# A change to a kernel

A Trainium2 kernel in Tile for eight cores. Each change is traced through the code before it is run; then its result is given, and at the end why.

## The reference

~~~python
import numpy as np
import jax
import jax.numpy as jnp
def _softmax(x, axis=-1):
    return jax.nn.softmax(x, axis=axis)
def _gelu(x):
    return jax.nn.gelu(x, approximate=True)
def _silu(x):
    return jax.nn.silu(x)
def _sigmoid(x):
    return jax.nn.sigmoid(x)
def _layernorm(x, axis=-1, eps=1e-05):
    m = jnp.mean(x, axis=axis, keepdims=True)
    v = jnp.var(x, axis=axis, keepdims=True)
    return (x - m) / jnp.sqrt(v + eps)
def _scatter_add(tgt, idx, src, axis=0):
    return tgt.at[idx].add(src)
def _segment_sum(src, seg, n):
    return jax.ops.segment_sum(src, seg, n)
kernel_name = 'mk_adaln_d1_jaxref_r8_571bf2'
def setup_float32(seed: int=0):
    np.random.seed(seed)
    _w = jnp.asarray
    def _L0_attn_setup():
        import jax, jax.numpy as jnp
        import numpy as np
        ROPE_THETA = 10000.0
        def rope(t, rot_dim):
            S = t.shape[-2]
            half = rot_dim // 2
            inv_freq = 1.0 / ROPE_THETA ** (jnp.arange(0, rot_dim, 2, dtype=jnp.float32) / rot_dim)
            freqs = jnp.arange(S, dtype=jnp.float32)[:, None] * inv_freq[None, :]
            freqs = jnp.repeat(freqs, 2, axis=-1)
            cos, sin = (jnp.cos(freqs), jnp.sin(freqs))
            t_rot, t_pass = (t[..., :rot_dim], t[..., rot_dim:])
            x = t_rot.reshape(*t_rot.shape[:-1], half, 2)
            rh = jnp.stack([-x[..., 1], x[..., 0]], axis=-1).reshape(t_rot.shape)
            t_rot = t_rot * cos + rh * sin
            return jnp.concatenate([t_rot, t_pass], axis=-1)
        def feature_map(x):
            norm = jnp.sqrt(jnp.sum(x * x, axis=-1, keepdims=True))
            return x / jnp.maximum(norm, 1e-12)
        key = jax.random.key(0)
        kx, kwi, kwo = jax.random.split(key, 3)
        B, S, D = (8, 512, 256)
        scale = 0.02
        return {'X': jax.random.normal(kx, (B, S, D), dtype=jnp.float32), 'W_in': jax.random.normal(kwi, (3 * D, D), dtype=jnp.float32) * scale, 'b_in': jnp.zeros((3 * D,), dtype=jnp.float32), 'W_out': jax.random.normal(kwo, (D, D), dtype=jnp.float32) * scale, 'b_out': jnp.zeros((D,), dtype=jnp.float32)}
    _L0_attn_in = _L0_attn_setup()
    def _L0_ffn_setup():
        import jax, jax.numpy as jnp
        import numpy as np
        E = 8
        H = 256
        F = 704
        TOPK = 2
        key = jax.random.key(0)
        ks = jax.random.split(key, 5)
        std = 0.02
        x = jax.random.normal(ks[0], (4, 256, H), dtype=jnp.float32)
        router_w = jax.random.normal(ks[1], (E, H), dtype=jnp.float32) * std
        Wg = jax.random.normal(ks[2], (E, F, H), dtype=jnp.float32) * std
        Wu = jax.random.normal(ks[3], (E, F, H), dtype=jnp.float32) * std
        Wd = jax.random.normal(ks[4], (E, H, F), dtype=jnp.float32) * std
        return {'x': x, 'router_w': router_w, 'Wg': Wg, 'Wu': Wu, 'Wd': Wd}
    _L0_ffn_in = _L0_ffn_setup()
    _L0_c = _w((lambda *s: np.random.randn(*s).astype(np.float32) * 0.05)(4, 256))
    _L0_wmod = _w((lambda *s: np.random.randn(*s).astype(np.float32) * 0.05)(256, 6 * 256) * 256 ** (-0.5))
    _d = {'L0_attn_X': _L0_attn_in['X'], 'L0_attn_W_in': _L0_attn_in['W_in'], 'L0_attn_b_in': _L0_attn_in['b_in'], 'L0_attn_W_out': _L0_attn_in['W_out'], 'L0_attn_b_out': _L0_attn_in['b_out'], 'L0_ffn_router_w': _L0_ffn_in['router_w'], 'L0_ffn_Wg': _L0_ffn_in['Wg'], 'L0_ffn_Wu': _L0_ffn_in['Wu'], 'L0_ffn_Wd': _L0_ffn_in['Wd'], 'L0_c': _L0_c, 'L0_wmod': _L0_wmod}
    _x0 = _d['L0_attn_X']
    _d['L0_attn_X'] = jax.random.normal(jax.random.fold_in(jax.random.key(0), 1), (4, 256, 256), dtype=_x0.dtype)
    del _x0
    return _d
def reference_float32(L0_attn_X, L0_attn_W_in, L0_attn_b_in, L0_attn_W_out, L0_attn_b_out, L0_ffn_router_w, L0_ffn_Wg, L0_ffn_Wu, L0_ffn_Wd, L0_c, L0_wmod):
    def _L0_attn_ref(X, W_in, b_in, W_out, b_out):
        import jax, jax.numpy as jnp
        import numpy as np
        ROPE_THETA = 10000.0
        def rope(t, rot_dim):
            S = t.shape[-2]
            half = rot_dim // 2
            inv_freq = 1.0 / ROPE_THETA ** (jnp.arange(0, rot_dim, 2, dtype=jnp.float32) / rot_dim)
            freqs = jnp.arange(S, dtype=jnp.float32)[:, None] * inv_freq[None, :]
            freqs = jnp.repeat(freqs, 2, axis=-1)
            cos, sin = (jnp.cos(freqs), jnp.sin(freqs))
            t_rot, t_pass = (t[..., :rot_dim], t[..., rot_dim:])
            x = t_rot.reshape(*t_rot.shape[:-1], half, 2)
            rh = jnp.stack([-x[..., 1], x[..., 0]], axis=-1).reshape(t_rot.shape)
            t_rot = t_rot * cos + rh * sin
            return jnp.concatenate([t_rot, t_pass], axis=-1)
        def feature_map(x):
            norm = jnp.sqrt(jnp.sum(x * x, axis=-1, keepdims=True))
            return x / jnp.maximum(norm, 1e-12)
        D = X.shape[-1]
        QKV = jnp.einsum('bsd,ed->bse', X, W_in) + b_in
        Q, K, V = jnp.split(QKV, 3, axis=-1)
        rot_dim = D // 2
        Q = rope(Q, rot_dim)
        K = rope(K, rot_dim)
        A = jnp.sum(feature_map(K) * V, axis=-2)
        Y = A[:, None, :] * Q
        Y = jnp.einsum('bsd,ed->bse', Y, W_out) + b_out
        return Y + X
    def _L0_ffn_ref(x, router_w, Wg, Wu, Wd):
        import jax, jax.numpy as jnp
        import numpy as np
        E = 8
        H = 256
        F = 704
        TOPK = 2
        orig_shape = x.shape
        xt = x.reshape(-1, orig_shape[-1])
        logits = xt @ router_w.T
        probs = jax.nn.softmax(logits, axis=-1)
        topk_w, topk_idx = jax.lax.top_k(probs, TOPK)
        topk_w = topk_w / jnp.sum(topk_w, axis=-1, keepdims=True)
        onehot = jax.nn.one_hot(topk_idx, E, dtype=topk_w.dtype)
        comb = jnp.einsum('tk,tke->te', topk_w, onehot)
        out = jnp.zeros_like(xt)
        for e in range(E):
            gate = jax.nn.silu(xt @ Wg[e].T)
            up = xt @ Wu[e].T
            out = out + gate * up @ Wd[e].T * comb[:, e:e + 1]
        return out.reshape(orig_shape)
    x = L0_attn_X
    mod = (_silu(L0_c) @ L0_wmod).reshape(L0_c.shape[0], 6, 1, -1)
    sa, ca, ga, sb, cb, gb = (mod[:, 0], mod[:, 1], mod[:, 2], mod[:, 3], mod[:, 4], mod[:, 5])
    ga = (2 * (ga >= 0) - 1) * jnp.maximum(jnp.abs(ga), 0.25)
    gb = (2 * (gb >= 0) - 1) * jnp.maximum(jnp.abs(gb), 0.25)
    h = _layernorm(x, axis=-1) * (1 + ca) + sa
    x = x + ga * _L0_attn_ref(h, L0_attn_W_in, L0_attn_b_in, L0_attn_W_out, L0_attn_b_out)
    h = _layernorm(x, axis=-1) * (1 + cb) + sb
    x = x + gb * _L0_ffn_ref(h, L0_ffn_router_w, L0_ffn_Wg, L0_ffn_Wu, L0_ffn_Wd)
    return x
_drawn_inputs = setup_float32
def setup_float32(seed=0):
    import zlib
    import numpy as np
    out = dict(_drawn_inputs(seed))
    spreads = {'L0_attn_b_in': (0.0, 0.66), 'L0_attn_b_out': (0.0, 0.348)}
    factors = {'L0_attn_W_in': 3.551,
     'L0_attn_W_out': 3.371,
     'L0_ffn_router_w': 8.0,
     'L0_ffn_Wg': 8.0,
     'L0_ffn_Wu': 8.0,
     'L0_ffn_Wd': 8.0}
    for name, (base, spread) in spreads.items():
        noise = np.random.default_rng([zlib.crc32(name.encode()), seed]).standard_normal(out[name].shape)
        drawn = base * np.exp(spread * noise) if base else spread * noise
        out[name] = jnp.asarray(drawn.astype(out[name].dtype))
    for name, factor in factors.items():
        out[name] = (out[name] * factor).astype(out[name].dtype)
    return out
def setup_inputs():
    return {k: jnp.asarray(v).astype(jnp.bfloat16) for k, v in setup_float32(0).items()}
def reference(**inputs):
    out = reference_float32(**{k: v.astype(jnp.float32) for k, v in inputs.items()})
    return jax.tree.map(lambda v: v.astype(jnp.bfloat16), out)
~~~

## The kernel

This version passes the check below.

~~~python
import numpy as np
import concourse.bass as bass
from concourse import mybir
from concourse.replica_groups import get_cc_xor_peer_info
BF = mybir.dt.bfloat16
FH = mybir.dt.float16
F32 = mybir.dt.float32
ACTF = mybir.ActivationFunctionType
ALU = mybir.AluOpType
AX = ("core_a", "core_b")
def input_shard_spec():
    return {
        "L0_attn_X": (AX, None, None),
        "L0_c": (AX, None),
        "L0_ffn_Wg": ("hbm", None, None),
        "L0_ffn_Wu": ("hbm", None, None),
        "L0_ffn_Wd": ("hbm", None, None),
    }
def _tables():
    inv = 1.0 / 10000.0 ** (np.arange(0, 128, 2, dtype=np.float64) / 128.0)
    fr = np.repeat(np.arange(256, dtype=np.float64)[:, None] * inv[None, :], 2, axis=1)
    sign = np.tile([-1.0, 1.0], 64)[None, :]
    cos, sin = np.cos(fr), np.sin(fr) * sign
    tok = lambda t: t.reshape(2, 128, 128).transpose(1, 0, 2).reshape(128, 256)
    cat = np.concatenate([np.eye(128), tok(cos), tok(sin), cos.T, sin.T], axis=1)
    return cat.astype(np.float16)
def kernel(tc, ins, outs):
    nc = tc.nc
    out = outs[0]
    X, C = ins["L0_attn_X"], ins["L0_c"]
    W_in, b_in = ins["L0_attn_W_in"], ins["L0_attn_b_in"]
    W_out, b_out = ins["L0_attn_W_out"], ins["L0_attn_b_out"]
    RW, Wg, Wu, Wd, WM = (ins["L0_ffn_router_w"], ins["L0_ffn_Wg"], ins["L0_ffn_Wu"],
                          ins["L0_ffn_Wd"], ins["L0_wmod"])
    V, S, G, T = nc.vector, nc.scalar, nc.gpsimd, nc.tensor
    tables = nc.inline_tensor(_tables(), name="const_tables")
    ET = mybir.EngineType
    with (
        tc.sbuf_pool(name="sb", bufs=1) as sb,
        tc.sbuf_pool(name="wk", bufs=3) as wk,
        tc.psum_pool(name="ps", bufs=8) as psp,
        tc.manual_schedule(engines={ET.PE, ET.Activation, ET.DVE, ET.Pool, ET.SP}),
    ):
        def ps(shape, dt=F32, name="ps"):
            return psp.tile(shape, dt, name=name, tag="ps")
        def swap(ap):
            return bass.AP(ap.tensor, ap.offset + 1, [*list(ap.ap)[:-1], [2, ap.shape[-1] // 2], [-1, 2]])
        x = sb.tile([128, 2, 256], BF, name="x")
        nc.sync.dma_start(out=x[:], in_=X[0].rearrange("(a p) d -> p a d", p=128))
        winT = sb.tile([128, 2, 768], BF, name="winT")
        nc.sync.dma_start(out=winT[:], in_=W_in[:, :], transpose=True)
        wmA = sb.tile([128, 2, 768], BF, name="wmA")
        wmB = sb.tile([128, 2, 768], BF, name="wmB")
        WMr = WM.rearrange("(k p) n -> p k n", p=128)
        S.dma_start(out=wmA[:], in_=WMr[:, :, 0:768])
        ccol = sb.tile([128, 2], BF, name="ccol")
        bocol = sb.tile([128, 2], BF, name="bocol")
        brow = sb.tile([1, 768], BF, name="brow")
        rw = sb.tile([8, 256], BF, name="rw")
        with nc.allow_non_contiguous_dma(reason="256 element vectors"):
            G.dma_start(out=ccol[:], in_=C[0].rearrange("(k p) -> p k", p=128))
            G.dma_start(out=brow[:], in_=b_in[:].rearrange("(o n) -> o n", o=1))
            G.dma_start(out=bocol[:], in_=b_out[:].rearrange("(k p) -> p k", p=128))
        tab = sb.tile([128, 1152], FH, name="tab")
        S.dma_start(out=tab[:], in_=tables[:, :])
        woutT = sb.tile([128, 2, 256], BF, name="woutT")
        nc.sync.dma_start(out=woutT[:], in_=W_out[:, :], transpose=True)
        wgT, wuT, wdT = [], [], []
        for p in range(2):
            for (lst, W, nm) in ((wgT, Wg, "wg"), (wuT, Wu, "wu")):
                t = sb.tile([128, 2, 1408], BF, name=f"{nm}T{p}")
                nc.sync.dma_start(out=t[:], in_=W[2 * p:2 * p + 2].rearrange("e f d -> (e f) d"),
                                  transpose=True)
                lst.append(t)
                if nm == "wg" and p == 0:
                    nc.sync.dma_start(out=wmB[:], in_=WMr[:, :, 768:1536])
            for q in range(2):
                e = 2 * p + q
                t = sb.tile([128, 6, 256], BF, name=f"wdT{e}")
                src = Wd[e]
                src = bass.AP(src.tensor, src.offset - 64 * q, [[704, 256], [1, 768]])
                nc.sync.dma_start(out=t[:], in_=src, transpose=True)
                wdT.append(t)
        ident = tab[:, 0:128]
        ones = sb.tile([128, 128], FH, name="ones")
        V.memset(ones[:], 1.0)
        onesr = sb.tile([1, 256], FH, name="onesr")
        V.memset(onesr[:], 1.0)
        mhalf = sb.tile([128, 2], F32, name="mhalf")
        V.memset(mhalf[:], -0.5)
        recvs = [sb.tile([128, 8, 128], F32, name=f"recv{a}") for a in range(2)]
        recv = [r[:].bitcast(BF) for r in recvs]
        V.memset(recvs[0][:], 0.0)
        two = lambda t: t.rearrange("p (i two) -> p i two", two=2)
        bqs = sb.tile([1, 128], BF, name="bqs")
        wqs = sb.tile([128, 2, 128], BF, name="wqs")
        G.tensor_copy(two(bqs[:]), swap(brow[:, 0:128]))
        for k in range(2):
            G.tensor_copy(two(wqs[:, k]), swap(winT[:, k, 0:128]))
        junk_ps = ps([128, 512], name="junk_ps")
        def warm(n, cols=512):
            for _ in range(n):
                T.matmul(junk_ps[:, 0:cols], ones[:],
                         ones[:].unsqueeze(1).to_broadcast([128, cols // 128, 128]), start=True, stop=True)
        warm(8)
        kps = ps([128, 2, 256], name="kps")
        vps = ps([128, 2, 256], name="vps")
        q1_ps = ps([128, 2, 256], name="q1")
        q2_ps = ps([128, 256], name="q2")
        for t, c0 in ((kps, 256), (vps, 512)):
            T.matmul(t[:], onesr[:, 0:128], brow[:, c0:c0 + 256].unsqueeze(1).to_broadcast([1, 2, 256]),
                     start=True, stop=False)
        T.matmul(q1_ps[:, 0], brow[:, 0:128], onesr[:], start=True, stop=False)
        T.matmul(q1_ps[:, 1], bqs[:], onesr[:], start=False, stop=False)
        T.matmul(q2_ps[:], brow[:, 128:256], onesr[:], start=True, stop=False)
        sf = sb.tile([128, 2], F32, name="sf")
        S.activation(sf[:], ccol[:], ACTF.Silu)
        shl = sb.tile([128, 2, 2], FH, name="shl")
        S.copy(shl[:, :, 0], sf[:])
        st1 = sb.tile([128, 2, 6], F32, name="st1")
        mv1 = sb.tile([128, 2, 2], F32, name="mv1")
        rs1 = sb.tile([128, 2], F32, name="rs1")
        for a in range(2):
            V.bn_stats(st1[:, a], x[:, a])
        for a in range(2):
            V.bn_aggr(mv1[:, a], st1[:, a])
        V.tensor_scalar(rs1[:], mv1[:, :, 1], 1e-5, None, ALU.add)
        G.tensor_tensor(rs1[:], rs1[:], mhalf[:], ALU.pow)
        pid = G.partition_id()
        G.dma_start(out=rw[0:4], in_=RW[bass.ds((pid % 2) * 4, 4), :])
        G.dma_start(out=rw[4:8], in_=RW[bass.ds(4 - (pid % 2) * 4, 4), :])
        G.memset(recvs[1][:], 0.0)
        V.tensor_tensor(shl[:, :, 1], sf[:], shl[:, :, 0], ALU.subtract)
        def mod_cols(w, p_):
            for j in range(6):
                for k in range(2):
                    for h in range(2):
                        T.matmul(p_[:, j:j + 1], w[:, k, j * 128:(j + 1) * 128], shl[:, k, h:h + 1],
                                 start=(j + k + h == 0), stop=(j == 5 and k + h == 2))
        def clamp(src, name):
            mag = sb.tile([128, 2], F32, name=name + "mag")
            sg = sb.tile([128, 2], F32, name=name + "sg")
            V.tensor_scalar(mag[:], src, 0.25, None, ALU.max)
            V.tensor_scalar(sg[:], src, -1.0, 0.25, ALU.mult, ALU.max)
            V.tensor_tensor(mag[:], mag[:], sg[:], ALU.max)
            V.tensor_scalar(sg[:], src, 0.0, 2.0, ALU.is_ge, ALU.mult)
            V.scalar_tensor_tensor(mag[:], sg[:], -1.0, mag[:], ALU.add, ALU.mult)
            return mag
        mcA_ps = ps([128, 6], name="mcA")
        mod_cols(wmA, mcA_ps)
        warm(1, 256)
        xh = sb.tile([128, 2, 256], FH, name="xh")
        mc1 = sb.tile([128, 6], F32, name="mc1")
        S.copy(mc1[:], mcA_ps[:])
        for a in range(2):
            V.tensor_scalar(xh[:, a], x[:, a], mv1[:, a, 0:1], rs1[:, a:a + 1], ALU.subtract, ALU.mult)
        V.tensor_scalar(mc1[:, 2:4], mc1[:, 2:4], 1.0, None, ALU.add)
        trs = [ps([128, 256], FH, name=f"tr1{k}") for k in range(2)]
        for a in range(2):
            for k in range(2):
                T.transpose(trs[k][:, a * 128:(a + 1) * 128], xh[:, a, k * 128:(k + 1) * 128], ident)
        hT = sb.tile([128, 2, 256], FH, name="hT")
        V.tensor_scalar(hT[:, 0], trs[0][:], mc1[:, 2:3], mc1[:, 0:1], ALU.mult, ALU.add)
        S.activation(hT[:, 1], trs[1][:], ACTF.Identity, bias=mc1[:, 1:2], scale=mc1[:, 3:4])
        for t, c0 in ((kps, 256), (vps, 512)):
            for k in range(2):
                for a in range(2):
                    T.matmul(t[:, a], hT[:, k, a * 128:(a + 1) * 128], winT[:, k, c0:c0 + 256],
                             start=False, stop=(k == 1 and a == 1))
        for k in range(2):
            T.matmul(q1_ps[:, 0], winT[:, k, 0:128], hT[:, k], start=False, stop=False)
            T.matmul(q1_ps[:, 1], wqs[:, k], hT[:, k], start=False, stop=(k == 1))
        for k in range(2):
            T.matmul(q2_ps[:], winT[:, k, 128:256], hT[:, k], start=False, stop=(k == 1))
        ga = clamp(mc1[:, 4:6], "ga")
        gabo = sb.tile([128, 2], F32, name="gabo")
        V.tensor_tensor(gabo[:], ga[:], bocol[:], ALU.mult)
        dg = sb.tile([128, 2, 128], FH, name="dg")
        dgb = sb.tile([128, 2, 128], FH, name="dgb")
        for k in range(2):
            V.tensor_scalar(dg[:, k], ident, ga[:, k:k + 1], None, ALU.mult)
        for k in range(2):
            S.activation(dgb[:, k], ident, ACTF.Copy, scale=gabo[:, k:k + 1])
        gr_ps = ps([128, 256], name="gr_ps")
        T.matmul(gr_ps[:], ones[:], dg[:].rearrange("p k d -> p (k d)"), start=True, stop=True)
        x2s = [ps([128, 256], name=f"x2{a}") for a in range(2)]
        for a in range(2):
            T.matmul(x2s[a][:], ident, x[:, a], start=True, stop=False)
            T.matmul(x2s[a][:], ones[:], dgb[:].rearrange("p k d -> p (k d)"), start=False, stop=False)
            for k in range(2):
                T.matmul(x2s[a][:, k * 128:(k + 1) * 128], hT[:, k, a * 128:(a + 1) * 128], dg[:, k],
                         start=False, stop=False)
        n2 = sb.tile([128, 2], F32, name="n2")
        junk = sb.tile([128, 2, 256], FH, name="junk")
        prod = sb.tile([128, 2, 256], FH, name="prod")
        t1 = sb.tile([128, 2, 128], FH, name="t1")
        t2 = sb.tile([128, 2, 128], FH, name="t2")
        kt = sb.tile([128, 2, 256], FH, name="kt")
        vt = sb.tile([128, 2, 256], FH, name="vt")
        cosK = tab[:, 128:384].rearrange("p (a d) -> p a d", a=2)
        sinK = tab[:, 384:640].rearrange("p (a i two) -> p a i two", a=2, two=2)
        grow = sb.tile([128, 256], FH, name="grow")
        S.copy(kt[:], kps[:])
        for a in range(2):
            S.activation(junk[:, a], kt[:, a], ACTF.Square, accum_out=n2[:, a:a + 1])
        S.copy(vt[:], vps[:])
        V.tensor_tensor(t1[:], kt[:, :, 0:128], cosK, ALU.mult)
        V.tensor_tensor(t2[:].rearrange("p a (i two) -> p a i two", two=2), swap(kt[:, :, 0:128]), sinK, ALU.mult)
        V.tensor_tensor(kt[:, :, 0:128], t1[:], t2[:], ALU.add)
        rnf = sb.tile([128, 2], F32, name="rnf")
        V.tensor_scalar(rnf[:], n2[:], 1e-24, None, ALU.max)
        G.tensor_tensor(rnf[:], rnf[:], mhalf[:], ALU.pow)
        V.tensor_copy(grow[:], gr_ps[:])
        V.tensor_tensor(prod[:], kt[:], vt[:], ALU.mult)
        rn = sb.tile([128, 2, 2], BF, name="rn")
        V.tensor_copy(rn[:, 0], rnf[:])
        V.tensor_tensor(rn[:, 1], rnf[:], rn[:, 0], ALU.subtract)
        A_ps = ps([128, 2], name="A")
        for d in (1, 0):
            for h in range(2):
                for a in range(2):
                    T.matmul(A_ps[:, d:d + 1], prod[:, a, d * 128:(d + 1) * 128], rn[:, h, a:a + 1],
                             start=(d == 1 and h + a == 0), stop=(d == 0 and h + a == 2))
        mcB_ps = ps([128, 6], name="mcB")
        mod_cols(wmB, mcB_ps)
        wog = sb.tile([128, 2, 256], FH, name="wog")
        V.tensor_tensor(wog[:], woutT[:], grow[:].unsqueeze(1).to_broadcast([128, 2, 256]), ALU.mult)
        qT = sb.tile([128, 2, 256], FH, name="qT")
        qs = sb.tile([128, 2, 256], FH, name="qs")
        S.copy(qs[:], q1_ps[:])
        S.copy(qT[:, 1], q2_ps[:])
        V.tensor_tensor(qs[:], qs[:], tab[:, 640:1152].rearrange("p (a d) -> p a d", a=2), ALU.mult)
        A_sb = sb.tile([128, 2], F32, name="A_sb")
        V.tensor_copy(A_sb[:], A_ps[:])
        wa = sb.tile([128, 2, 256], FH, name="wa")
        S.activation(wa[:, 1], wog[:, 1], ACTF.Copy, scale=A_sb[:, 1:2])
        V.tensor_scalar(wa[:, 0], wog[:, 0], A_sb[:, 0:1], None, ALU.mult)
        V.tensor_tensor(qT[:, 0], qs[:, 0], qs[:, 1], ALU.add)
        warm(2)
        for a in range(2):
            for k in (1, 0):
                T.matmul(x2s[a][:], qT[:, k, a * 128:(a + 1) * 128], wa[:, k],
                         start=False, stop=(k == 0))
        mc2 = sb.tile([128, 6], F32, name="mc2")
        S.copy(mc2[:], mcB_ps[:])
        rT_ps = ps([128, 2, 8], name="rT")
        for k in range(2):
            T.matmul(rT_ps[:, k], rw[:, k * 128:(k + 1) * 128], tab[0:8, 0:8], start=(k == 0), stop=(k == 1))
        rT = sb.tile([128, 2, 8], BF, name="rT_s")
        S.copy(rT[:], rT_ps[:])
        st2 = sb.tile([128, 2, 6], F32, name="st2")
        mv2 = sb.tile([128, 2, 2], F32, name="mv2")
        rs2 = sb.tile([128, 2], F32, name="rs2")
        nm2 = sb.tile([128, 2], F32, name="nm2")
        for a in range(2):
            V.bn_stats(st2[:, a], x2s[a][:])
        for a in range(2):
            V.bn_aggr(mv2[:, a], st2[:, a])
        V.tensor_scalar(rs2[:], mv2[:, :, 1], 1e-5, None, ALU.add)
        G.tensor_tensor(rs2[:], rs2[:], mhalf[:], ALU.pow)
        V.tensor_scalar(mc2[:, 2:4], mc2[:, 2:4], 1.0, None, ALU.add)
        gb = clamp(mc2[:, 4:6], "gb")
        rgb = sb.tile([128, 2], F32, name="rgb")
        V.reciprocal(rgb[:], gb[:])
        V.scalar_tensor_tensor(nm2[:], mv2[:, :, 0], -1.0, rs2[:], ALU.mult, ALU.mult)
        xhi = sb.tile([128, 2, 256], FH, name="xhi")
        S.activation(xhi[:, 1], x2s[1][:], ACTF.Identity, bias=nm2[:, 1:2], scale=rs2[:, 1:2])
        V.tensor_scalar(xhi[:, 0], x2s[0][:], mv2[:, 0, 0:1], rs2[:, 0:1], ALU.subtract, ALU.mult)
        tr2 = [ps([128, 256], FH, name=f"tr2{k}") for k in range(2)]
        warm(4)
        for a in range(2):
            for k in range(2):
                T.transpose(tr2[k][:, a * 128:(a + 1) * 128], xhi[:, a, k * 128:(k + 1) * 128], ident)
        h2T = sb.tile([128, 2, 256], FH, name="h2T")
        V.tensor_scalar(h2T[:, 0], tr2[0][:], mc2[:, 2:3], mc2[:, 0:1], ALU.mult, ALU.add)
        S.activation(h2T[:, 1], tr2[1][:], ACTF.Identity, bias=mc2[:, 1:2], scale=mc2[:, 3:4])
        segs = {}
        for e in range(4):
            base, q = 11 * (e // 2), e % 2
            for i in range(6):
                if q == 0:
                    segs.setdefault(base + i, []).append((e, i, slice(0, 128) if i < 5 else slice(0, 64)))
                else:
                    segs.setdefault(base + 5 + i, []).append((e, i, slice(0, 128) if i else slice(64, 128)))
        oacc, started = {}, set()
        left = {(e, a): 6 for e in range(4) for a in range(2)}
        acc = sb.tile([128, 2, 256], F32, name="acc")
        comb = sb.tile([128, 2, 4], F32, name="comb")
        acts = {}
        def gate_up(g):
            tiles, toks = g
            w_ = (toks.stop - toks.start)
            n = len(tiles)
            gp = ps([128, 512], name="gp")
            up = ps([128, 512], name="up")
            for (dst, w) in ((gp, wgT), (up, wuT)):
                for i, j in enumerate(tiles):
                    t, jj = w[j // 11], j % 11
                    for k in range(2):
                        T.matmul(dst[:, i * w_:(i + 1) * w_], t[:, k, jj * 128:(jj + 1) * 128], h2T[:, k, toks],
                                 start=(k == 0), stop=(k == 1))
            sg = wk.tile([128, 512], BF, name="sg")
            S.activation(sg[:, 0:n * w_], gp[:, 0:n * w_], ACTF.Silu)
            at = wk.tile([128, 512], BF, name="at")
            V.tensor_tensor(at[:, 0:n * w_], sg[:, 0:n * w_], up[:, 0:n * w_], ALU.mult)
            acts[g] = at
        def down(g):
            tiles, toks = g
            w_ = (toks.stop - toks.start)
            at = acts.pop(g)
            for i, j in enumerate(tiles):
                for (e, idx, rows) in segs[j]:
                    key = e if e < 2 else 2 + toks.start // 128
                    for a in range(toks.start // 128, toks.stop // 128):
                        okey = (e, -1) if e < 2 else (e, a)
                        if okey not in oacc:
                            oacc[okey] = ps([128, 512], name="oacc")
                        left[e, a] -= 1
                        o_ = oacc[okey][:, a * 256:(a + 1) * 256]
                        c0 = i * w_ + a * 128 - toks.start
                        T.matmul(o_, at[rows, c0:c0 + 128], wdT[e][rows, idx, :],
                                 start=(okey not in started), stop=(left[e, a] == 0 and (e > 1 or a == 1)))
                        started.add(okey)
                        if left[e, a] == 0 and (e > 1 or a == 1):
                            for a_ in ((a,) if e > 1 else (0, 1)):
                                V.scalar_tensor_tensor(acc[:, a_], oacc[okey][:, a_ * 256:(a_ + 1) * 256],
                                                       comb[:, a_, e:e + 1], acc[:, a_], ALU.mult, ALU.add)
        both = slice(0, 256)
        groups = [((2 * g, 2 * g + 1), both) for g in range(5)] + [((10,), both)]
        for a in range(2):
            sl = slice(a * 128, (a + 1) * 128)
            groups += [((11, 12, 13, 14), sl), ((15, 16, 17, 18), sl), ((19, 20, 21), sl)]
        gate_up(groups[0])
        lg_ps = ps([128, 2, 8], name="lg")
        for a in range(2):
            for k in range(2):
                T.matmul(lg_ps[:, a, :], h2T[:, k, a * 128:(a + 1) * 128], rT[:, k, :],
                         start=(a + k == 0), stop=(a + k == 2))
        dgB = sb.tile([128, 2, 2, 128], FH, name="dgB")
        for h, s_ in enumerate((gb, rgb)):
            for k in range(2):
                V.tensor_scalar(dgB[:, h, k], ident, s_[:, k:k + 1], None, ALU.mult)
        gbr_ps = ps([128, 512], name="gbr")
        T.matmul(gbr_ps[:], ones[:], dgB[:].rearrange("p h k d -> p (h k d)"), start=True, stop=True)
        gbr = sb.tile([128, 2, 256], F32, name="gbr_s")
        S.copy(gbr[:], gbr_ps[:].rearrange("p (h d) -> p h d", h=2))
        lg = sb.tile([128, 2, 8], F32, name="lg_s")
        top = sb.tile([128, 2, 8], F32, name="top")
        mid = sb.tile([128, 2], F32, name="mid")
        th = sb.tile([128, 2, 4], F32, name="th")
        sel = sb.tile([128, 2, 4], F32, name="sel")
        V.tensor_copy(lg[:], lg_ps[:])
        for a in range(2):
            V.max(top[:, a], lg[:, a, 0:8])
        V.tensor_tensor(mid[:], top[:, :, 0], top[:, :, 1], ALU.add)
        V.tensor_scalar(mid[:], mid[:], -0.5, None, ALU.mult)
        for a in range(2):
            S.activation(th[:, a], lg[:, a, 0:4], ACTF.Tanh, bias=mid[:, a:a + 1])
            V.tensor_scalar(sel[:, a], lg[:, a, 0:4], top[:, a, 1:2], 0.5, ALU.is_ge, ALU.mult)
        V.scalar_tensor_tensor(comb[:], th[:], 1.0, sel[:], ALU.add, ALU.mult)
        for a in range(2):
            V.scalar_tensor_tensor(acc[:, a], x2s[a][:], 0.5, gbr[:, 1], ALU.mult, ALU.mult)
        y = [sb.tile([128, 256], BF, name=f"y{a}") for a in range(2)]
        o = sb.tile([128, 2, 4, 256], BF, name="o")
        def gather(cc, a):
            s_ = cc.sems[a]
            V.tensor_tensor(y[a][:], acc[:, a], gbr[:, 0], ALU.mult)
            for arm in tc.SwitchCoreId([ET.Pool], n=128):
                r = arm.logical % 8
                info = get_cc_xor_peer_info(arm.logical, r)
                cc.remote_dma(recv[a][:, r], y[a][:], remote_sem=s_,
                              pid=info.peer_pid, routing_id=info.peer_routing_id,
                              dma_engine_mask=info.peer_dma_mask)
                if r == 0:
                    total = sum(bin(get_cc_xor_peer_info(arm.logical + q, q).peer_dma_mask).count("1")
                                for q in range(8))
                    cc.wait_inc(s_, total, acquire=[recvs[a][:]])
        def finish(a):
            for h in range(2):
                rr = recv[a][:, 4 * h:4 * h + 4].rearrange("p (b two) d -> p b two d", two=2)
                V.tensor_add(o[:, a, 2 * h:2 * h + 2], rr[:, :, 0], rr[:, :, 1])
                nc.sync.dma_start(out=out[2 * h:2 * h + 2, a * 128:(a + 1) * 128, :].rearrange("b p d -> p b d"),
                                  in_=o[:, a, 2 * h:2 * h + 2])
        for i, g in enumerate(groups[1:9]):
            gate_up(g)
            down(groups[i])
        gate_up(groups[9])
        down(groups[8])
        with tc.collective(replica_groups=[list(range(8))], shared_outs=[r[:] for r in recvs], sems=2) as cc:
            gather(cc, 0)
            for i in (10, 11):
                gate_up(groups[i])
                down(groups[i - 1])
            down(groups[11])
            finish(0)
            gather(cc, 1)
            finish(1)
~~~

## The check

Each version is built for the chip and then run in the instruction-level simulator with its race detector on. The run must end, and the outputs must be finite and agree with the reference within bounds. A version can fail by a data race, a semaphore race, a deadlock, NaN or inf, wrong values, a read of memory that it has not written, or a refusal by the build. The simulator fills memory that was never written with NaN and refuses most reads of bytes that still belong to an earlier tile. Tile gives a tile its slot at its first write; tiles of one tag take their slots in the order in which the code first writes them, while other ready work may be reordered; a deadlock over slots is found when the kernel is built. The race detector takes semaphore waits and drains, with what follows from them, as order. Queue order serves between TensorE's matmuls and transposes, except in the row-tile case below; on another engine it does not order a compute instruction's write after an earlier compute instruction's read, whatever the distance. It also counts as data races, when nothing orders them, two engines on one PSUM bank and 32-partition quadrant, reads included; two matmuls from different row tiles of one tiling mode into one bank and quadrant; and two Pool instructions in which different Q7 cores both read or both write the same 16 partitions, the cores being counted from each operand's start partition. A wait on an engine's compute instruction covers its earlier compute instructions. Most reads of SBUF or PSUM bytes last written under another tensor's name are refused, padding included.

## Change 1, to the kernel above

~~~diff
--- before.py
+++ after.py
@@ -47,22 +47,27 @@
             return bass.AP(ap.tensor, ap.offset + 1, [*list(ap.ap)[:-1], [2, ap.shape[-1] // 2], [-1, 2]])
         x = sb.tile([128, 2, 256], BF, name="x")
         nc.sync.dma_start(out=x[:], in_=X[0].rearrange("(a p) d -> p a d", p=128))
-        winT = sb.tile([128, 2, 768], BF, name="winT")
-        nc.sync.dma_start(out=winT[:], in_=W_in[:, :], transpose=True)
-        wmA = sb.tile([128, 2, 768], BF, name="wmA")
-        wmB = sb.tile([128, 2, 768], BF, name="wmB")
-        WMr = WM.rearrange("(k p) n -> p k n", p=128)
-        S.dma_start(out=wmA[:], in_=WMr[:, :, 0:768])
         ccol = sb.tile([128, 2], BF, name="ccol")
         bocol = sb.tile([128, 2], BF, name="bocol")
         brow = sb.tile([1, 768], BF, name="brow")
         rw = sb.tile([8, 256], BF, name="rw")
         with nc.allow_non_contiguous_dma(reason="256 element vectors"):
             G.dma_start(out=ccol[:], in_=C[0].rearrange("(k p) -> p k", p=128))
-            G.dma_start(out=brow[:], in_=b_in[:].rearrange("(o n) -> o n", o=1))
             G.dma_start(out=bocol[:], in_=b_out[:].rearrange("(k p) -> p k", p=128))
+        nc.sync.dma_start(out=brow[:], in_=b_in[:].rearrange("(o n) -> o n", o=1))
         tab = sb.tile([128, 1152], FH, name="tab")
-        S.dma_start(out=tab[:], in_=tables[:, :])
+        nc.sync.dma_start(out=tab[:, 0:128], in_=tables[:, 0:128])
+        wmA = sb.tile([128, 2, 768], BF, name="wmA")
+        wmB = sb.tile([128, 2, 768], BF, name="wmB")
+        WMr = WM.rearrange("(k p) n -> p k n", p=128)
+        nc.sync.dma_start(out=wmA[:], in_=WMr[:, :, 0:768])
+        winT = sb.tile([128, 2, 768], BF, name="winT")
+        nc.sync.dma_start(out=winT[:], in_=W_in[:, :], transpose=True)
+        warm_in = sb.tile([1, 1], F32, name="warm_in")
+        V.memset(warm_in[:], 0.0)
+        warm_out = sb.tile([1, 1], F32, name="warm_out")
+        S.activation(warm_out[:], warm_in[:], ACTF.Silu)
+        S.dma_start(out=tab[:, 128:1152], in_=tables[:, 128:1152])
         woutT = sb.tile([128, 2, 256], BF, name="woutT")
         nc.sync.dma_start(out=woutT[:], in_=W_out[:, :], transpose=True)
         wgT, wuT, wdT = [], [], []
@@ -92,27 +97,22 @@
         recv = [r[:].bitcast(BF) for r in recvs]
         V.memset(recvs[0][:], 0.0)
         two = lambda t: t.rearrange("p (i two) -> p i two", two=2)
-        bqs = sb.tile([1, 128], BF, name="bqs")
-        wqs = sb.tile([128, 2, 128], BF, name="wqs")
-        G.tensor_copy(two(bqs[:]), swap(brow[:, 0:128]))
-        for k in range(2):
-            G.tensor_copy(two(wqs[:, k]), swap(winT[:, k, 0:128]))
         junk_ps = ps([128, 512], name="junk_ps")
         def warm(n, cols=512):
             for _ in range(n):
                 T.matmul(junk_ps[:, 0:cols], ones[:],
                          ones[:].unsqueeze(1).to_broadcast([128, cols // 128, 128]), start=True, stop=True)
-        warm(8)
-        kps = ps([128, 2, 256], name="kps")
-        vps = ps([128, 2, 256], name="vps")
+        warm(6)
+        kvs = [ps([128, 512], name=f"kv{a}") for a in range(2)]
         q1_ps = ps([128, 2, 256], name="q1")
         q2_ps = ps([128, 256], name="q2")
-        for t, c0 in ((kps, 256), (vps, 512)):
-            T.matmul(t[:], onesr[:, 0:128], brow[:, c0:c0 + 256].unsqueeze(1).to_broadcast([1, 2, 256]),
-                     start=True, stop=False)
+        for a in range(2):
+            T.matmul(kvs[a][:], onesr[:, 0:128], brow[:, 256:768], start=True, stop=False)
+        T.matmul(q2_ps[:], brow[:, 128:256], onesr[:], start=True, stop=False)
+        bqs = sb.tile([1, 128], BF, name="bqs")
+        G.tensor_copy(two(bqs[:]), swap(brow[:, 0:128]))
         T.matmul(q1_ps[:, 0], brow[:, 0:128], onesr[:], start=True, stop=False)
         T.matmul(q1_ps[:, 1], bqs[:], onesr[:], start=False, stop=False)
-        T.matmul(q2_ps[:], brow[:, 128:256], onesr[:], start=True, stop=False)
         sf = sb.tile([128, 2], F32, name="sf")
         S.activation(sf[:], ccol[:], ACTF.Silu)
         shl = sb.tile([128, 2, 2], FH, name="shl")
@@ -120,76 +120,71 @@
         st1 = sb.tile([128, 2, 6], F32, name="st1")
         mv1 = sb.tile([128, 2, 2], F32, name="mv1")
         rs1 = sb.tile([128, 2], F32, name="rs1")
+        xh = sb.tile([128, 2, 256], FH, name="xh")
         for a in range(2):
             V.bn_stats(st1[:, a], x[:, a])
-        for a in range(2):
             V.bn_aggr(mv1[:, a], st1[:, a])
-        V.tensor_scalar(rs1[:], mv1[:, :, 1], 1e-5, None, ALU.add)
-        G.tensor_tensor(rs1[:], rs1[:], mhalf[:], ALU.pow)
+            V.tensor_scalar(rs1[:, a:a + 1], mv1[:, a, 1:2], 1e-5, None, ALU.add)
+            G.tensor_tensor(rs1[:, a:a + 1], rs1[:, a:a + 1], mhalf[:, 0:1], ALU.pow)
+        for a in range(2):
+            V.tensor_scalar(xh[:, a], x[:, a], mv1[:, a, 0:1], rs1[:, a:a + 1], ALU.subtract, ALU.mult)
+        V.tensor_tensor(shl[:, :, 1], sf[:], shl[:, :, 0], ALU.subtract)
+        wqs = sb.tile([128, 2, 128], BF, name="wqs")
+        for k in range(2):
+            G.tensor_copy(two(wqs[:, k]), swap(winT[:, k, 0:128]))
         pid = G.partition_id()
         G.dma_start(out=rw[0:4], in_=RW[bass.ds((pid % 2) * 4, 4), :])
         G.dma_start(out=rw[4:8], in_=RW[bass.ds(4 - (pid % 2) * 4, 4), :])
-        G.memset(recvs[1][:], 0.0)
-        V.tensor_tensor(shl[:, :, 1], sf[:], shl[:, :, 0], ALU.subtract)
-        def mod_cols(w, p_):
-            for j in range(6):
+        misc = ps([128, 512], name="misc")
+        def mod_cols(w, c0, js, halves):
+            n = len(js) * 2 * halves
+            i = 0
+            for j in js:
                 for k in range(2):
-                    for h in range(2):
-                        T.matmul(p_[:, j:j + 1], w[:, k, j * 128:(j + 1) * 128], shl[:, k, h:h + 1],
-                                 start=(j + k + h == 0), stop=(j == 5 and k + h == 2))
+                    for h in range(halves):
+                        T.matmul(misc[:, c0 + j:c0 + j + 1], w[:, k, j * 128:(j + 1) * 128], shl[:, k, h:h + 1],
+                                 start=(i == 0), stop=(i == n - 1))
+                        i += 1
         def clamp(src, name):
             mag = sb.tile([128, 2], F32, name=name + "mag")
             sg = sb.tile([128, 2], F32, name=name + "sg")
+            sn = sb.tile([128, 2], F32, name=name + "sn")
             V.tensor_scalar(mag[:], src, 0.25, None, ALU.max)
             V.tensor_scalar(sg[:], src, -1.0, 0.25, ALU.mult, ALU.max)
+            V.tensor_scalar(sn[:], src, 0.0, 2.0, ALU.is_ge, ALU.mult)
             V.tensor_tensor(mag[:], mag[:], sg[:], ALU.max)
-            V.tensor_scalar(sg[:], src, 0.0, 2.0, ALU.is_ge, ALU.mult)
-            V.scalar_tensor_tensor(mag[:], sg[:], -1.0, mag[:], ALU.add, ALU.mult)
+            V.scalar_tensor_tensor(mag[:], sn[:], -1.0, mag[:], ALU.add, ALU.mult)
             return mag
-        mcA_ps = ps([128, 6], name="mcA")
-        mod_cols(wmA, mcA_ps)
-        warm(1, 256)
-        xh = sb.tile([128, 2, 256], FH, name="xh")
+        mod_cols(wmA, 0, range(4), 1)
         mc1 = sb.tile([128, 6], F32, name="mc1")
-        S.copy(mc1[:], mcA_ps[:])
-        for a in range(2):
-            V.tensor_scalar(xh[:, a], x[:, a], mv1[:, a, 0:1], rs1[:, a:a + 1], ALU.subtract, ALU.mult)
+        S.copy(mc1[:, 0:4], misc[:, 0:4])
         V.tensor_scalar(mc1[:, 2:4], mc1[:, 2:4], 1.0, None, ALU.add)
         trs = [ps([128, 256], FH, name=f"tr1{k}") for k in range(2)]
         for a in range(2):
             for k in range(2):
                 T.transpose(trs[k][:, a * 128:(a + 1) * 128], xh[:, a, k * 128:(k + 1) * 128], ident)
+        mod_cols(wmA, 0, (4, 5), 2)
+        warm(1)
         hT = sb.tile([128, 2, 256], FH, name="hT")
         V.tensor_scalar(hT[:, 0], trs[0][:], mc1[:, 2:3], mc1[:, 0:1], ALU.mult, ALU.add)
         S.activation(hT[:, 1], trs[1][:], ACTF.Identity, bias=mc1[:, 1:2], scale=mc1[:, 3:4])
-        for t, c0 in ((kps, 256), (vps, 512)):
-            for k in range(2):
-                for a in range(2):
-                    T.matmul(t[:, a], hT[:, k, a * 128:(a + 1) * 128], winT[:, k, c0:c0 + 256],
-                             start=False, stop=(k == 1 and a == 1))
+        for a in range(2):
+            for k in range(2):
+                T.matmul(kvs[a][:], hT[:, k, a * 128:(a + 1) * 128], winT[:, k, 256:768],
+                         start=False, stop=(k == 1))
         for k in range(2):
             T.matmul(q1_ps[:, 0], winT[:, k, 0:128], hT[:, k], start=False, stop=False)
             T.matmul(q1_ps[:, 1], wqs[:, k], hT[:, k], start=False, stop=(k == 1))
         for k in range(2):
             T.matmul(q2_ps[:], winT[:, k, 128:256], hT[:, k], start=False, stop=(k == 1))
+        S.copy(mc1[:, 4:6], misc[:, 4:6])
         ga = clamp(mc1[:, 4:6], "ga")
         gabo = sb.tile([128, 2], F32, name="gabo")
-        V.tensor_tensor(gabo[:], ga[:], bocol[:], ALU.mult)
+        G.tensor_tensor(gabo[:], ga[:], bocol[:], ALU.mult)
         dg = sb.tile([128, 2, 128], FH, name="dg")
         dgb = sb.tile([128, 2, 128], FH, name="dgb")
         for k in range(2):
-            V.tensor_scalar(dg[:, k], ident, ga[:, k:k + 1], None, ALU.mult)
-        for k in range(2):
-            S.activation(dgb[:, k], ident, ACTF.Copy, scale=gabo[:, k:k + 1])
-        gr_ps = ps([128, 256], name="gr_ps")
-        T.matmul(gr_ps[:], ones[:], dg[:].rearrange("p k d -> p (k d)"), start=True, stop=True)
-        x2s = [ps([128, 256], name=f"x2{a}") for a in range(2)]
-        for a in range(2):
-            T.matmul(x2s[a][:], ident, x[:, a], start=True, stop=False)
-            T.matmul(x2s[a][:], ones[:], dgb[:].rearrange("p k d -> p (k d)"), start=False, stop=False)
-            for k in range(2):
-                T.matmul(x2s[a][:, k * 128:(k + 1) * 128], hT[:, k, a * 128:(a + 1) * 128], dg[:, k],
-                         start=False, stop=False)
+            G.tensor_scalar(dgb[:, k], ident, gabo[:, k:k + 1], None, ALU.mult)
         n2 = sb.tile([128, 2], F32, name="n2")
         junk = sb.tile([128, 2, 256], FH, name="junk")
         prod = sb.tile([128, 2, 256], FH, name="prod")
@@ -199,78 +194,95 @@
         vt = sb.tile([128, 2, 256], FH, name="vt")
         cosK = tab[:, 128:384].rearrange("p (a d) -> p a d", a=2)
         sinK = tab[:, 384:640].rearrange("p (a i two) -> p a i two", a=2, two=2)
-        grow = sb.tile([128, 256], FH, name="grow")
-        S.copy(kt[:], kps[:])
+        S.copy(kt[:, 0], kvs[0][:, 0:256])
+        for k in range(2):
+            V.tensor_scalar(dg[:, k], ident, ga[:, k:k + 1], None, ALU.mult)
+        V.tensor_copy(kt[:, 1], kvs[1][:, 0:256])
         for a in range(2):
             S.activation(junk[:, a], kt[:, a], ACTF.Square, accum_out=n2[:, a:a + 1])
-        S.copy(vt[:], vps[:])
+        S.copy(vt[:, 0], kvs[0][:, 256:512])
         V.tensor_tensor(t1[:], kt[:, :, 0:128], cosK, ALU.mult)
         V.tensor_tensor(t2[:].rearrange("p a (i two) -> p a i two", two=2), swap(kt[:, :, 0:128]), sinK, ALU.mult)
-        V.tensor_tensor(kt[:, :, 0:128], t1[:], t2[:], ALU.add)
         rnf = sb.tile([128, 2], F32, name="rnf")
         V.tensor_scalar(rnf[:], n2[:], 1e-24, None, ALU.max)
         G.tensor_tensor(rnf[:], rnf[:], mhalf[:], ALU.pow)
-        V.tensor_copy(grow[:], gr_ps[:])
-        V.tensor_tensor(prod[:], kt[:], vt[:], ALU.mult)
-        rn = sb.tile([128, 2, 2], BF, name="rn")
-        V.tensor_copy(rn[:, 0], rnf[:])
-        V.tensor_tensor(rn[:, 1], rnf[:], rn[:, 0], ALU.subtract)
-        A_ps = ps([128, 2], name="A")
-        for d in (1, 0):
-            for h in range(2):
-                for a in range(2):
-                    T.matmul(A_ps[:, d:d + 1], prod[:, a, d * 128:(d + 1) * 128], rn[:, h, a:a + 1],
-                             start=(d == 1 and h + a == 0), stop=(d == 0 and h + a == 2))
-        mcB_ps = ps([128, 6], name="mcB")
-        mod_cols(wmB, mcB_ps)
-        wog = sb.tile([128, 2, 256], FH, name="wog")
-        V.tensor_tensor(wog[:], woutT[:], grow[:].unsqueeze(1).to_broadcast([128, 2, 256]), ALU.mult)
+        V.tensor_tensor(kt[:, :, 0:128], t1[:], t2[:], ALU.add)
+        V.tensor_copy(vt[:, 1], kvs[1][:, 256:512])
         qT = sb.tile([128, 2, 256], FH, name="qT")
         qs = sb.tile([128, 2, 256], FH, name="qs")
         S.copy(qs[:], q1_ps[:])
         S.copy(qT[:, 1], q2_ps[:])
+        T.matmul(misc[:, 256:512], ones[:], dg[:].rearrange("p k d -> p (k d)"), start=True, stop=True)
+        x2s = [ps([128, 256], name=f"x2{a}") for a in range(2)]
+        for a in range(2):
+            T.matmul(x2s[a][:], ident, x[:, a], start=True, stop=False)
+            for k in range(2):
+                T.matmul(x2s[a][:, k * 128:(k + 1) * 128], hT[:, k, a * 128:(a + 1) * 128], dg[:, k],
+                         start=False, stop=False)
+        mod_cols(wmB, 8, range(6), 2)
+        for a in range(2):
+            T.matmul(x2s[a][:], ones[:], dgb[:].rearrange("p k d -> p (k d)"), start=False, stop=False)
+        for k in range(2):
+            T.matmul(misc[:, 32 + 8 * k:40 + 8 * k], rw[:, k * 128:(k + 1) * 128], tab[0:8, 0:8],
+                     start=(k == 0), stop=(k == 1))
+        grow = sb.tile([128, 256], FH, name="grow")
+        S.copy(grow[:], misc[:, 256:512])
+        mc2 = sb.tile([128, 6], F32, name="mc2")
+        S.copy(mc2[:], misc[:, 8:14])
+        rT = sb.tile([128, 2, 8], BF, name="rT_s")
+        S.copy(rT[:], misc[:, 32:48].rearrange("p (k e) -> p k e", k=2))
+        V.tensor_tensor(prod[:], kt[:], vt[:], ALU.mult)
         V.tensor_tensor(qs[:], qs[:], tab[:, 640:1152].rearrange("p (a d) -> p a d", a=2), ALU.mult)
+        rn = sb.tile([128, 2, 2], BF, name="rn")
+        V.tensor_copy(rn[:, 0], rnf[:])
+        V.tensor_tensor(rn[:, 1], rnf[:], rn[:, 0], ALU.subtract)
+        wog = sb.tile([128, 2, 256], FH, name="wog")
+        V.tensor_tensor(wog[:], woutT[:], grow[:].unsqueeze(1).to_broadcast([128, 2, 256]), ALU.mult)
+        V.tensor_tensor(qT[:, 0], qs[:, 0], qs[:, 1], ALU.add)
+        A_ps = misc[:, 16:18]
+        for d in range(2):
+            for h in range(2):
+                for a in range(2):
+                    T.matmul(A_ps[:, d:d + 1], prod[:, a, d * 128:(d + 1) * 128], rn[:, h, a:a + 1],
+                             start=(d + h + a == 0), stop=(d + h + a == 3))
         A_sb = sb.tile([128, 2], F32, name="A_sb")
         V.tensor_copy(A_sb[:], A_ps[:])
         wa = sb.tile([128, 2, 256], FH, name="wa")
-        S.activation(wa[:, 1], wog[:, 1], ACTF.Copy, scale=A_sb[:, 1:2])
-        V.tensor_scalar(wa[:, 0], wog[:, 0], A_sb[:, 0:1], None, ALU.mult)
-        V.tensor_tensor(qT[:, 0], qs[:, 0], qs[:, 1], ALU.add)
-        warm(2)
-        for a in range(2):
-            for k in (1, 0):
+        for k in range(2):
+            V.tensor_scalar(wa[:, k], wog[:, k], A_sb[:, k:k + 1], None, ALU.mult)
+        warm(2, 256)
+        for a in range(2):
+            for k in range(2):
                 T.matmul(x2s[a][:], qT[:, k, a * 128:(a + 1) * 128], wa[:, k],
-                         start=False, stop=(k == 0))
-        mc2 = sb.tile([128, 6], F32, name="mc2")
-        S.copy(mc2[:], mcB_ps[:])
-        rT_ps = ps([128, 2, 8], name="rT")
-        for k in range(2):
-            T.matmul(rT_ps[:, k], rw[:, k * 128:(k + 1) * 128], tab[0:8, 0:8], start=(k == 0), stop=(k == 1))
-        rT = sb.tile([128, 2, 8], BF, name="rT_s")
-        S.copy(rT[:], rT_ps[:])
+                         start=False, stop=(k == 1))
         st2 = sb.tile([128, 2, 6], F32, name="st2")
         mv2 = sb.tile([128, 2, 2], F32, name="mv2")
         rs2 = sb.tile([128, 2], F32, name="rs2")
         nm2 = sb.tile([128, 2], F32, name="nm2")
         for a in range(2):
             V.bn_stats(st2[:, a], x2s[a][:])
-        for a in range(2):
             V.bn_aggr(mv2[:, a], st2[:, a])
-        V.tensor_scalar(rs2[:], mv2[:, :, 1], 1e-5, None, ALU.add)
-        G.tensor_tensor(rs2[:], rs2[:], mhalf[:], ALU.pow)
+            V.tensor_scalar(rs2[:, a:a + 1], mv2[:, a, 1:2], 1e-5, None, ALU.add)
+            G.tensor_tensor(rs2[:, a:a + 1], rs2[:, a:a + 1], mhalf[:, 0:1], ALU.pow)
         V.tensor_scalar(mc2[:, 2:4], mc2[:, 2:4], 1.0, None, ALU.add)
         gb = clamp(mc2[:, 4:6], "gb")
         rgb = sb.tile([128, 2], F32, name="rgb")
         V.reciprocal(rgb[:], gb[:])
-        V.scalar_tensor_tensor(nm2[:], mv2[:, :, 0], -1.0, rs2[:], ALU.mult, ALU.mult)
         xhi = sb.tile([128, 2, 256], FH, name="xhi")
+        V.tensor_scalar(xhi[:, 0], x2s[0][:], mv2[:, 0, 0:1], rs2[:, 0:1], ALU.subtract, ALU.mult)
+        V.scalar_tensor_tensor(nm2[:, 1:2], mv2[:, 1, 0:1], -1.0, rs2[:, 1:2], ALU.mult, ALU.mult)
         S.activation(xhi[:, 1], x2s[1][:], ACTF.Identity, bias=nm2[:, 1:2], scale=rs2[:, 1:2])
-        V.tensor_scalar(xhi[:, 0], x2s[0][:], mv2[:, 0, 0:1], rs2[:, 0:1], ALU.subtract, ALU.mult)
+        dgB = sb.tile([128, 2, 2, 128], FH, name="dgB")
+        for h, s_ in enumerate((gb, rgb)):
+            for k in range(2):
+                G.tensor_scalar(dgB[:, h, k], ident, s_[:, k:k + 1], None, ALU.mult)
+        G.memset(recvs[1][:], 0.0)
         tr2 = [ps([128, 256], FH, name=f"tr2{k}") for k in range(2)]
-        warm(4)
+        warm(9)
         for a in range(2):
             for k in range(2):
                 T.transpose(tr2[k][:, a * 128:(a + 1) * 128], xhi[:, a, k * 128:(k + 1) * 128], ident)
+        warm(1)
         h2T = sb.tile([128, 2, 256], FH, name="h2T")
         V.tensor_scalar(h2T[:, 0], tr2[0][:], mc2[:, 2:3], mc2[:, 0:1], ALU.mult, ALU.add)
         S.activation(h2T[:, 1], tr2[1][:], ACTF.Identity, bias=mc2[:, 1:2], scale=mc2[:, 3:4])
@@ -330,26 +342,19 @@
         for a in range(2):
             sl = slice(a * 128, (a + 1) * 128)
             groups += [((11, 12, 13, 14), sl), ((15, 16, 17, 18), sl), ((19, 20, 21), sl)]
+        for a in range(2):
+            for k in range(2):
+                T.matmul(misc[:, 64 + 8 * a:72 + 8 * a], h2T[:, k, a * 128:(a + 1) * 128], rT[:, k, :],
+                         start=(a + k == 0), stop=(a + k == 2))
         gate_up(groups[0])
-        lg_ps = ps([128, 2, 8], name="lg")
-        for a in range(2):
-            for k in range(2):
-                T.matmul(lg_ps[:, a, :], h2T[:, k, a * 128:(a + 1) * 128], rT[:, k, :],
-                         start=(a + k == 0), stop=(a + k == 2))
-        dgB = sb.tile([128, 2, 2, 128], FH, name="dgB")
-        for h, s_ in enumerate((gb, rgb)):
-            for k in range(2):
-                V.tensor_scalar(dgB[:, h, k], ident, s_[:, k:k + 1], None, ALU.mult)
-        gbr_ps = ps([128, 512], name="gbr")
-        T.matmul(gbr_ps[:], ones[:], dgB[:].rearrange("p h k d -> p (h k d)"), start=True, stop=True)
-        gbr = sb.tile([128, 2, 256], F32, name="gbr_s")
-        S.copy(gbr[:], gbr_ps[:].rearrange("p (h d) -> p h d", h=2))
+        gate_up(groups[1])
+        T.matmul(misc[:, 0:512], ones[:], dgB[:].rearrange("p h k d -> p (h k d)"), start=True, stop=True)
         lg = sb.tile([128, 2, 8], F32, name="lg_s")
         top = sb.tile([128, 2, 8], F32, name="top")
         mid = sb.tile([128, 2], F32, name="mid")
         th = sb.tile([128, 2, 4], F32, name="th")
         sel = sb.tile([128, 2, 4], F32, name="sel")
-        V.tensor_copy(lg[:], lg_ps[:])
+        V.tensor_copy(lg[:], misc[:, 64:80].rearrange("p (a e) -> p a e", a=2))
         for a in range(2):
             V.max(top[:, a], lg[:, a, 0:8])
         V.tensor_tensor(mid[:], top[:, :, 0], top[:, :, 1], ALU.add)
@@ -358,6 +363,8 @@
             S.activation(th[:, a], lg[:, a, 0:4], ACTF.Tanh, bias=mid[:, a:a + 1])
             V.tensor_scalar(sel[:, a], lg[:, a, 0:4], top[:, a, 1:2], 0.5, ALU.is_ge, ALU.mult)
         V.scalar_tensor_tensor(comb[:], th[:], 1.0, sel[:], ALU.add, ALU.mult)
+        gbr = sb.tile([128, 2, 256], F32, name="gbr_s")
+        S.copy(gbr[:], misc[:].rearrange("p (h d) -> p h d", h=2))
         for a in range(2):
             V.scalar_tensor_tensor(acc[:, a], x2s[a][:], 0.5, gbr[:, 1], ALU.mult, ALU.mult)
         y = [sb.tile([128, 256], BF, name=f"y{a}") for a in range(2)]
@@ -381,9 +388,10 @@
                 V.tensor_add(o[:, a, 2 * h:2 * h + 2], rr[:, :, 0], rr[:, :, 1])
                 nc.sync.dma_start(out=out[2 * h:2 * h + 2, a * 128:(a + 1) * 128, :].rearrange("b p d -> p b d"),
                                   in_=o[:, a, 2 * h:2 * h + 2])
-        for i, g in enumerate(groups[1:9]):
-            gate_up(g)
-            down(groups[i])
+        down(groups[0])
+        for i in range(2, 9):
+            gate_up(groups[i])
+            down(groups[i - 1])
         gate_up(groups[9])
         down(groups[8])
         with tc.collective(replica_groups=[list(range(8))], shared_outs=[r[:] for r in recvs], sems=2) as cc:
~~~

### Trace

1. Hunks, in order.
 - Loads: `brow`, `tab[:, 0:128]` and `wmA` move to the sync queue; the rest of `tab` stays on the scalar queue; `warm_in`/`warm_out` are added.
 - Warm-up: `kps`/`vps` become two [128, 512] tiles `kvs`; `bqs` moves lower.
 - First norm: done per token half; `wqs` moves; the `recvs[1]` memset leaves this place; one bank `misc` replaces `mcA`, `gr_ps`, `A`, `mcB`, `rT`, `lg` and `gbr`; `mod_cols` takes columns and halves; `clamp` gains `sn`.
 - Attention: `gabo` and `dgb` go to Pool; `kt`/`vt` copies are split between ScalarE and VectorE; the x2 matmuls are reordered.
 - Second norm: per half; `dgB` goes to Pool; the `recvs[1]` memset lands here.
 - Router: logits go to `misc[:, 64:80]`, then two `gate_up` calls, then a matmul into `misc[:, 0:512]`; the logits copy and the `gbr` copy follow.
 - Main loop: indices shift by one.

2. Loads. Is every byte of `tab` written before use? Columns 0:128 come from one DMA and 128:1152 from the other, together 1152; `ident` uses the first, `cosK`, `sinK` and `tab[:, 640:1152]` the second. All transposing DMAs remain on `nc.sync`, so no second transpose stream appears. `warm_in` is memset before `S.activation(warm_out[:], warm_in[:], ACTF.Silu)`. Closed.

3. `kvs`. [128, 512] F32 is 2048 bytes, one bank. The bias matmul has `start=True` over all 512 columns from `brow[:, 256:768]`; the two `hT` matmuls follow with `start=False`, N=512. K is columns 0:256, V is 256:512, which the copies `kvs[0][:, 0:256]` and `kvs[0][:, 256:512]` match. ScalarE reads `kvs[0]` and VectorE reads `kvs[1]`, different banks. `q1` opens with `start=True` on half 0, and half 1 uses `start=False` onto cleared bits, hence overwrites. Closed.

4. First norm. For a=0 then 1: `bn_stats`, `bn_aggr`, the add, then Pool's `pow` on [128, 1] slices. `xh` reads `rs1` afterwards in program order, and Tile supplies the wait. `shl[:, :, 1]` is written before the `halves=2` calls; the first call uses only `h=0`, which drops the fp16 residue of silu(c) for the shift and scale, an error of about 2^-11 of small terms. Every Pool compute operand starts at partition 0, so each core keeps to its own 16 partitions. Closed on these lines.

5. PSUM slots, 8 of tag `ps`. First writes: junk, kv0, kv1, q2, q1, misc, tr10, tr11: eight. The `x2` pair is first written after `hT` consumed the `trs` tiles and after the K, V and Q copies, so slots are free. Then junk, misc, x2 twice and tr2 twice make six. At `gate_up(groups[0])`, misc and x2 twice plus `gp`, `up` make five; `gate_up(groups[1])` makes at most seven. `down(groups[0])` comes after misc and x2 have had their last reads. No cycle over slots.

6. The shared bank under `has_written`. The Trainium skill's PSUM page says a first-matmul flag clears bits over the whole 2 KiB bank and the written quadrants, but leaves data. Could one group's start spoil another still open?
 - `mod_cols(wmA, 0, range(4), 1)`: 8 matmuls, start at i=0, stop at i=7; columns 1 to 3 overwrite on their first write. Complete before the next.
 - `(4, 5)` with two halves: 8 matmuls, complete; columns 0:4 keep their data.
 - `misc[:, 256:512]` is a single matmul.
 - `mod_cols(wmB, 8, range(6), 2)`: 24 matmuls on columns 8:14.
 - Router weights: columns 32:40 with start, 40:48 without, bits clear, so overwritten.
 - `A_ps`: start at d+h+a=0, stop at 3, columns 16:18.
 - Logits: (a,k)=(0,0) start, (0,1) adds, (1,0) overwrites, (1,1) adds.
 No two groups are open together. The K=8 matmul occupies a single row tile of its tiling mode, so no pair of different row tiles of one mode meets in the bank. Closed.

7. Data lifetime in the same bank. Each region must be read before another matmul covers its columns.
 - Columns 0:4 are read by `S.copy(mc1[:, 0:4], ...)`, and 4:6 by the later copy; neither is overwritten in between.
 - 256:512, 8:14 and 32:48 are copied to `grow`, `mc2` and `rT`; the `A_ps` matmul that follows uses 16:18.
 - 16:18 is copied to `A_sb` before the logits.
 - 64:80, the logits: the writer is `T.matmul(misc[:, 64 + 8 * a:72 + 8 * a], ...)`. Next come `gate_up(groups[0])`, `gate_up(groups[1])`, neither of which reads `misc`. Then `T.matmul(misc[:, 0:512], ones[:], dgB[:]..., start=True, stop=True)`. Only after it stands `V.tensor_copy(lg[:], misc[:, 64:80]...)`.
 Does anything read 64:80 earlier? No line between does. The last matmul has `start=True` and covers columns 64 to 79, so it overwrites the logits.

8. Could scheduling put the copy before that matmul? The tile is the same, `misc`, and the copy follows the write in program order, so Tile records a read-after-write dependency on the 512-column matmul and a write-after-write from the logits to it. The copy must wait for the matmul. The result is therefore the same on every schedule.

9. What `lg` holds. The matmul is ones.T @ [diag(gb) | diag(rgb)], so column c < 256 is gb[c] on every partition. Thus `lg[:, a, e]` = gb[64 + 8a + e], the same for all tokens of a half. The modulation product is small (silu of about 0.05-sized values against weights of 0.05/16), so the clamp leaves each gb at ±0.25. Whenever at least two of the eight are +0.25, the top two are equal, `mid` is -0.25, and every expert with +0.25 gets `sel`=0.5, tanh 0, weight 0.5; the others get 0. If fewer are positive, the weights are still functions of gb alone. More than two experts per token can be selected, and none depends on the token. The values are finite: no division or log follows, and `rgb` is at most 4 in magnitude.

10. Size of the effect. With gate and up standard deviation near 2.5 (256 terms at 0.16) and 704 terms in the down product, an expert's output is of order ten, times gb 0.25. Wrong routing shifts outputs by order one. No bound meant to accept bf16 rounding absorbs that.

11. Remaining places. `gbr` is copied from the full bank after the matmul, correct. `dgB` on Pool reads SBUF only, as do `gabo` and `dgb`, so no PSUM operand reaches Pool. `recvs[1]` is cleared on Pool before the collective opens. Main loop: gate_up 0 and 1, down 0, then i=2 gives gate_up 2 and down 1, a middle trip i=5 gives 5 and 4, the last i=8 gives 8 and 7, then gate_up 9 and down 8; each group once, at most three `at` tiles live, `wk` has three. `acc` is initialised before `down(groups[0])`. SBUF growth is about 128 bytes per partition.

12. Weighing. Slots, flags, Pool legality, DMA streams and loop indices close. One fault stands, certain on every schedule: the logits are overwritten by the gate broadcast before `V.tensor_copy(lg[:], ...)` reads them. All accesses are ordered and all bytes written, so neither a race nor an unwritten read is expected; the forecast is a run that ends with finite, wrong outputs.

Verdict before the run: it gives wrong values (chance of passing: 3 in 100).

### Result

The version gave wrong values.

~~~text
AssertionError: relative error 1.184427e+00 > 2e-2
assert 1.184427066968914 < 0.02
~~~

## Trying a fix

Steps 7 and 8 found it: the `start=True` matmul into `misc[:, 0:512]` replaces the logits in `misc[:, 64:80]` before `V.tensor_copy(lg[:], ...)`. Routing by `gb`, as step 9 derives, explains the 1.184427 against 0.02. The copy must precede that matmul.

~~~diff
--- before.py
+++ after.py
@@ -349,5 +349,4 @@
         gate_up(groups[0])
         gate_up(groups[1])
-        T.matmul(misc[:, 0:512], ones[:], dgB[:].rearrange("p h k d -> p (h k d)"), start=True, stop=True)
         lg = sb.tile([128, 2, 8], F32, name="lg_s")
         top = sb.tile([128, 2, 8], F32, name="top")
@@ -356,4 +355,5 @@
         sel = sb.tile([128, 2, 4], F32, name="sel")
         V.tensor_copy(lg[:], misc[:, 64:80].rearrange("p (a e) -> p a e", a=2))
+        T.matmul(misc[:, 0:512], ones[:], dgB[:].rearrange("p h k d -> p (h k d)"), start=True, stop=True)
         for a in range(2):
             V.max(top[:, a], lg[:, a, 0:8])
~~~

The copy now reads the real logits, and the broadcast waits for it before overwriting the bank. VectorE reaches the copy after products that need only earlier matmuls, so no cycle forms; the `gbr` copy still follows the broadcast. Slot use is unchanged, at most eight with the first `oacc`. The remaining risk is a second numerical fault hidden by wrong routing, such as the dropped silu residue, which looks far below the bound. Chance of passing: 93 in 100.

The patched version passed the check.

The run confirms that reading the logits before the broadcast closes the fault; the patched version was not run on a chip. It cures the fault by moving one line, the broadcast matmul, and keeps the shared bank. It gives up an overlap: the broadcast now waits for the `lg` copy, which stands on VectorE behind the products of both `gate_up` calls. The other column ranges of `misc` are read before they are rewritten, so no other place needs mending.

## Why change 1 failed

The deciding rule is the code's own order: a copy that follows a matmul on the same columns reads what that matmul wrote. The Trainium skill's PSUM page agrees: a matmul with the first-matmul flag overwrites the elements it writes. In the starting kernel the logits had their own tile `lg_ps` and the broadcast had `gbr_ps`. A chip would execute the same ordered overwrite and give the same wrong routing (not run).

The trace in hindsight. Step 7 decided it, and step 8 rightly made it certain on every schedule.

Step 5 counts the live tiles rightly: `misc`, two `x2s` and two `tr2`, with `junk_ps`, are six, and `junk_ps` has its last use at `warm(1)`. So `misc`, `x2s` twice and two `gp`/`up` pairs make seven, within the eight slots.

The result leaves the other closings of steps 2 to 6 and 11 unshaken: the patched version, which differs only in the place of the broadcast matmul, passed. Step 10 was an estimate of size, and the measured error bears it out. Step 4's dropped `h=1` half for the shift and scale also stands in the patched version.

To carry over. When separate PSUM tiles are merged into one bank, list for each column range its write, its last read and the next matmul covering those columns. A correctly ordered overwrite through the same tile, with no group open in the bank, raises no race and shows only as wrong values.
